# A change to a kernel

A Trainium2 kernel in raw Bass. Each change is traced through the code before it is run; then its result is given, and at the end why.

## The inputs

The reference program's inputs, by name, type and shape:

~~~text
x: float32 [8, 112, 512]
ctx_2048: float32 [8, 375, 512]
L0_attn_W_K: float32 [16, 128, 512]
L0_attn_W_Q: float32 [16, 128, 512]
L0_attn_W_V: float32 [16, 128, 512]
L0_attn_W_O: float32 [512, 2048]
L0_xattn_Wq: float32 [512, 512]
L0_xattn_Wk: float32 [512, 512]
L0_xattn_Wv: float32 [512, 512]
L0_ffn_gate_w: float32 [8, 512]
L0_ffn_expert_gate: float32 [8, 352, 512]
L0_ffn_expert_up: float32 [8, 352, 512]
L0_ffn_expert_down: float32 [8, 512, 352]
L0_ffn_shared_gate: float32 [704, 512]
L0_ffn_shared_up: float32 [704, 512]
L0_ffn_shared_down: float32 [512, 704]
~~~

## The kernel

This version passes the check below. Parts that the changes do not touch are left out, as marked.

~~~python
from contextlib import ExitStack
import concourse.bass as bass
from concourse import mybir
F32 = mybir.dt.float32
F32R = mybir.dt.float32r
U32 = mybir.dt.uint32
ALU = mybir.AluOpType
ACT = mybir.ActivationFunctionType
X = mybir.AxisListType.X
NB, T, D, NT = 8, 112, 512, 896
HT = NT // 2
KC = 4
NH, DH = 16, 128
# ... lines 14 to 20 stand in the diff
    def needs(self, *tokens):
        for t in tokens:
            if t is None:
                continue
            if isinstance(t, list):
                self.needs(*t)
                continue
            key, sem, value = t
            if self.met.get(key, 0) < value:
                self.met[key] = value
                self.ops.append(("wait", sem, value))
    def __call__(self, fn, *tokens, inc=True):
        self.needs(*tokens)
        if inc:
            self.n += 1
            self.ops.append(("do", fn, self.sem))
# ... lines 37 to 39 left out
    def load(self, fn, lane, *tokens):
        self.needs(*tokens)
        lane[2] += 16
        self.ops.append(("dma", fn, lane[1]))
        return (lane[0], lane[1], lane[2])
    def last(self):
        return (self.name, self.sem, self.n) if self.n else None
    def play(self, eng):
        for kind, a, b in self.ops:
            if kind == "wait":
                eng.wait_ge(a, b)
            elif kind == "dma":
                a(eng).then_inc(b, 16)
            elif b is None:
# ... lines 54 to 60 stand in the diff
        top = nc.sbuf_usable_end & ~31
        def sb(name, shape, dt):
            n = 4
            for s in shape[1:]:
                n *= s
            t = nc.alloc_sbuf_tensor_at(name, shape, dt, offset=place[0])
            place[0] += n + 31 & ~31
            assert place[0] <= top, (name, place[0], top)
            return t
        banks = [stack.enter_context(nc.psum_tensor(f"bank{i}", [128, 512], F32)) for i in range(8)]
        def queue(name):
            return Queue(name, stack.enter_context(nc.semaphore("q_" + name)))
        pe, act, dve, pool, sp = (queue(n) for n in ("pe", "act", "dve", "pool", "sp"))
        def lane(name):
            return [name, stack.enter_context(nc.semaphore("d_" + name)), 0]
        def mm(out, w, m, start, stop, *needs, inc=False):
            return pe(lambda e: e.matmul(out, w, m, start=start, stop=stop), *needs, inc=inc)
        def mm3(out, w, m, first, last, *needs, inc=False):
            mm(out, w[0], m[0], first, False, *needs)
            mm(out, w[1], m[0], False, False)
            return mm(out, w[0], m[1], False, last, inc=inc)
        def tr(out, in_, idn, *needs, inc=False):
            return pe(lambda e: e.transpose(out, in_, idn), *needs, inc=inc)
        def copy_act(out, in_, *needs):
            return act(lambda e: e.activation(out, in_, ACT.Copy), *needs)
        def copy_dve(out, in_, *needs):
            return dve(lambda e: e.tensor_copy(out, in_), *needs)
        def tt(q, out, a, b, op, *needs):
            return q(lambda e: e.tensor_tensor(out, a, b, op), *needs)
        def split(out, src, *needs, lo=None):
            th = copy_act(out[0], src, *needs)
            return tt(lo or dve, out[1], src, out[0].bitcast(F32), ALU.subtract, th)
        def pair(name, shape):
            return sb(name + "_hi", shape, F32R), sb(name + "_lo", shape, F32R)
        def at(p, *idx):
            return p[0].__getitem__(idx), p[1].__getitem__(idx)
        ident = sb("ident", [128, 128], F32)
        xs = sb("xs", [T, NB, D], F32)
        xT = pair("xT", [128, KC, NT])
        st = sb("st", [128, NB, 6], F32)
        mv = sb("mv", [128, NB, 2], F32)
        ve = sb("ve", [128, NB], F32)
        rstd = sb("rstd", [128, NB], F32)
# ... lines 104 to 110 stand in the diff
            return act(lambda e: e.activation(y, y, ACT.Exp, scale=-0.5), t)
        def rsqrt_end(y, v, tmp, t, *free):
            t = dve(lambda e: e.scalar_tensor_tensor(tmp, y, -0.5, y, ALU.mult, ALU.mult), t, *free)
            t = tt(dve, tmp, tmp, v, ALU.mult, t)
            return dve(lambda e: e.scalar_tensor_tensor(y, tmp, 1.5, y, ALU.add, ALU.mult), t)
# ... lines 116 to 120 left out
        def ln_stats(rows, j, R, *needs):
            t = dve(lambda e: e.bn_stats(st[0:R, j, :], rows), *needs)
# ... lines 123 to 131 left out
        def ln_turn(i, t, R, bank, free, x_free, at0):
            for k in range(KC):
                tp = tr(bank[:, k * R:(k + 1) * R], xn[i][0:R, k * 128:(k + 1) * 128], ident[0:R, 0:R],
                        t, t_id, free, inc=k == KC - 1)
            xn_free[i] = tp
            to = at(xT, slice(None), slice(None), slice(at0, at0 + R))
            src = bank[:, 0:KC * R].rearrange("p (k t) -> p k t", k=KC)
# ... lines 139 to 152 left out
        wv = pair("wv", [128, KC, 256])
        wo_f = sb("wo_f", [128, 2, D], F32)
        wo = pair("wo", [128, 2, D])
# ... lines 156 to 158 left out
        pp = [sb(f"pp{i}", [T, 4, T], F32) for i in range(2)]
        pt = [sb(f"pt{i}", [T, 4 * T], F32) for i in range(2)]
        zT = pair("zT", [128, 2, NT])
        nm = [sb(f"nm{i}", [T, 4], F32) for i in range(2)]
        rs = [sb(f"rs{i}", [T, 4], F32) for i in range(2)]
        rc = [sb(f"rc{i}", [T, 4], F32) for i in range(2)]
        end_a = place[0]
        ctx = [pair(f"ctx{i}", [128, KC, MS]) for i in range(2)]
        start_p = place[0]
        assert start_p <= top - 32768
        place[0] = top - 32768
        wkv = pair("wkv", [128, KC, 2, D])
# ... lines 171 to 177 stand in the diff
        pj_free, s_free, tb_free = [None] * 4, [None] * 2, [None] * 2
        n_pj = [0]
        def pj_next():
            i = n_pj[0] % 4
            n_pj[0] += 1
            return i
        ISQ = 1.0 / float(DH) ** 0.5
        def prep_wqk(h, free):
            i = h % 2
            t = sp.load(lambda e: e.dma_start(wqk_f[i][:, :, :], wqk_d[h]), l_wqk[i], wqk_stage[i])
            t = split(at(wqk[i], slice(None)), wqk_f[i][:, :, :], t, free, lo=pool)
# ... lines 189 to 205 left out
        for j in range(4):
            t_x.append(sp.load(lambda e, j=j: e.dma_start(xa[:, j, :], x_d[j]), l_x[j]))
            if j == 0:
                t_id = sp.load(lambda e: e.dma_start(ident[:, :], ident_d), l_c)
        t_xT = [None] * NA
        t_rs = {}
# ... lines 212 to 217 stand in the diff
        t_wvp = prep_wv(0, None)
        for j in range(NA):
            t_rs[j] = ln_stats(xa[:, j, :], j, 128, t_x[j])
            t_rs[j] = rsqrt_start(rstd[:, j:j + 1], ve[:, j:j + 1], t_rs[j])
            if j >= 1:
                norm_first(j - 1)
        norm_first(NA - 1)
        t_mask = sp.load(lambda e: e.dma_start(mask[:, :], mask_d), l_m)
# ... lines 226 to 263 left out
        def scores(h):
            q = qk[h % 2]
            for g in range(2):
# ... lines 267 to 276 left out
                for c in range(4):
                    t_sm[g] = act(lambda e, g=g, c=c: e.activation(
                        pp[g][:, c, :], sm[g][:, c, :], ACT.Exp, bias=nm[g][:, c:c + 1], scale=ISQ,
                        accum_out=rs[g][:, c:c + 1]), t, t_pt_pe[g])
# ... lines 281 to 286 left out
        def transpose_p(h):
            for g in range(2):
                for c in range(4):
                    t = tr(TB[g][0:T, c * T:(c + 1) * T], pp[g][:, c, :], ident[0:T, 0:T], t_pn[g], tb_free[g],
                           inc=c == 3)
# ... lines 292 to 319 left out
        def prep_wkv(k, stage):
            t = sp.load(lambda e: e.dma_start(wv_f[:, :, :].rearrange("p a n -> p (a n)"),
                                              wkv_d[:, k * 1024:(k + 1) * 1024]), l_wx, stage)
            t_wkv.append(split(at(wkv, slice(None), k), wv_f[:, :, :].rearrange("p (a b) n -> p a (b n)", a=2),
                               t, lo=pool))
        l_cx = [lane("cx0"), lane("cx1")]
# ... lines 326 to 329 left out
        normalise(0)
        for h in range(NH):
            if h + 1 < NH:
                project_qk(h + 1)
            if h + 2 < NH:
# ... lines 335 to 340 stand in the diff
            if h + 1 < NH:
                scores(h + 1)
            weighted_v(h)
            if h + 1 < NH:
                normalise(h + 1)
            if h == NH - 2:
                t_wqx = sp.load(lambda e: e.dma_start(wqx_f[:, :, :].rearrange("p a n -> p (a n)"), wqx_d), l_wq, wqk_stage)
            if h == NH - 1:
                prep_wkv(3, t_wkv[-1])
                for m in range(2):
                    f = wo_f[:, :, :].rearrange("p a n -> p (a n)")[:, m * 512:m * 512 + 500]
                    t = sp.load(lambda e, f=f, m=m: e.dma_start(f, ctx_d[0, m].rearrange("p a n -> p (a n)")),
# ... lines 353 to 372 left out
        done_a = [q.last() for q in (pe, act, dve, pool)]
        xn_use[0] = 1
        NU = 2 * NB
        place[0] = start_p
        def sbl(name, shape, dt):
            n = 4
            for s in shape[1:]:
                n *= s
            n = n + 31 & ~31
            for region in regions:
                if region[0] + n <= region[1]:
                    t = nc.alloc_sbuf_tensor_at(name, shape, dt, offset=region[0])
                    region[0] += n
                    return t
            raise AssertionError((name, regions))
# ... lines 388 to 397 left out
        kk = [sbl(f"kk{i}", [MS, XH, 4, 16], F32R) for i in range(2)]
        ctx += [pairl(f"ctx{i}", [128, KC, MS]) for i in (2, 3)]
        ctx_f = [sbl(f"ctx_f{i}", [128, KC, MS], F32) for i in range(2)]
        ee = [sbl(f"ee{i}", [MS, 4 * T], F32) for i in range(3)]
        ep += [pairl(f"ep{i}", [MS, 4 * T]) for i in (4, 5)]
        oo = [sbl(f"oo{i}", [VW, 4 * T], F32) for i in range(2)]
        kn = [sbl(f"kn{i}", [MS, 256], F32) for i in range(2)]
        ss = [sbl(f"ss{i}", [MS, XH], F32) for i in range(2)]
        rr = [sbl(f"rr{i}", [MS, XH], F32) for i in range(2)]
        rq = [sbl(f"rq{i}", [MS, XH], F32) for i in range(2)]
        zz = sbl("zz", [T, 4, 16], F32)
# ... lines 409 to 424 stand in the diff
            pool(lambda e, i=i: e.memset(vb[i][:, :, :, 32:33].bitcast(F32), 1.0), done_a)
            t_one = pool(lambda e, i=i: e.memset(vb[i][:, :, :, 33:34].bitcast(F32), 0.0), done_a)
        t_zero = [dve(lambda e, i=i: e.memset(qT[i][:, :, :, :].bitcast(F32), 0.0), done_a) for i in range(2)]
        KB, SX, AB, TX = banks[0:2], banks[2:5], banks[5], banks[6:8]
        kb_free, sx_free, tx_free = pj_free[0:2], [pj_free[2], pj_free[3], s_free[0]], list(tb_free)
        ab_free = s_free[1]
        n_kb, n_sx, n_tx, n_ep = [0], [0], [0], [0]
        def turn(c, n):
            i = c[0] % n
            c[0] += 1
            return i
# ... lines 436 to 468 left out
        def rows_square(u, m):
            i, r, R, t = rows[u, m]
            src = KB[i][0:R, 0:256]
# ... lines 472 to 477 left out
        def rows_sum(u, m):
            i, r, R, t, t_s, t_v = rows[u, m]
# ... lines 480 to 486 left out
        def rows_root(u, m):
            i, r, R, t = rows[u, m][0:4]
# ... lines 489 to 491 left out
        def rows_finish(u, m):
            i, r, R, t, t_s, t_v = rows[u, m]
# ... lines 494 to 501 left out
            row = kn[r][0:R, :].rearrange("p (h d) -> p h d", d=16)
            twice = row.unsqueeze(2).to_broadcast([R, XH, 2, 16])
            o = kk[r][0:R, :, :, :]
            if m == kx:
                hi, lo, first = o[:, :, 0:2, :], o[:, :, 2:4, :], o[:, :, 0, :]
# ... lines 507 to 512 left out
        def rows_turn(u, m):
            i, r, R, t = rows.pop((u, m))[0:4]
            s = kk[r][0:R, :, :, :].bitcast(F32).rearrange("p (g h) a d -> p g (h a d)", h=2)
            for c in range(2):
# ... lines 517 to 519 left out
                src = TX[i][:, 0:4 * R].rearrange("p (g t) -> p g t", g=4)
# ... lines 521 to 586 left out
        def out_add(u, q):
            nonlocal t_zz
            b, hf = u // 2, u % 2
            j, tp = outs.pop((u, q))
            o = SX[j][0:T, 0:4 * VW].rearrange("p (c w) -> p c w", w=VW)
            t0 = dve(lambda e: e.reciprocal(zc[:, :], o[:, :, 32]), tp, t_zz)
            t1 = dve(lambda e: e.tensor_reduce(zz[:, :, :], o[:, :, 0:32].rearrange("p c (a d) -> p c d a", a=2),
                                               X, ALU.add), tp, t_zz)
            sx_free[j] = t1
            t = tt(dve, zz[:, :, :], zz[:, :, :], zc[:, :].unsqueeze(2).to_broadcast([T, 4, 16]), ALU.mult, t0, t1)
            n = (hf * XH + 4 * q) * 16
            t_zz = t_row2[b] = tt(dve, xs[:, b, n:n + 64].rearrange("p (c d) -> p c d", d=16),
# ... lines 599 to 607 stand in the diff
                t_n2[b] = ln_stats(xs[:, b, :], b, T, t_rows[b], t_xa)
            elif part == 1:
                t_n2[b] = rsqrt_start(rstd[0:T, b:b + 1], ve[0:T, b:b + 1], t_n2[b])
            elif part == 2:
                t_n2[b] = ln_scale(xs[:, b, :], b, T, t_n2[b])
                t_ln[b] = t_n2[b][1]
            elif part == 3:
                j = turn(n_tx, 2)
                t_n2[b] = (j,) + ln_turn(*t_n2[b], T, TX[j], tx_free[j], done_a, b * T)
            else:
                j, *rest = t_n2[b]
                tx_free[j] = t_xT2[b] = ln_rest(*rest)
        def third_norm(b, part):
            if part == 0:
                t_n3[b] = ln_stats(xs[:, b, :], b, T, t_row2[b])
            elif part == 1:
                t_n3[b] = rsqrt_start(rstd[0:T, b:b + 1], ve[0:T, b:b + 1], t_n3[b])
            elif part == 2:
                t_n3[b] = ln_scale(xs[:, b, :], b, T, t_n3[b])
            elif part == 3:
                j = turn(n_tx, 2)
                t_n3[b] = (j,) + ln_turn(*t_n3[b], T, TX[j], tx_free[j], t_q_pe[b], b * T)
# ... lines 630 to 635 stand in the diff
                    rows_pe(*new)
            boundary = nxt and nxt[1] == 0
            if old:
                rows_turn(*old)
# ... lines 640 to 642 left out
            if norm and norm[2] == 1:
                norm[0](*norm[1:])
# ... lines 645 to 650 left out
            if norm and norm[2] == 3:
                norm[0](*norm[1:])
                norm[0](norm[1], 4)
            if nxt:
                score_split(*nxt)
            if not boundary:
                project()
            if prev:
                out_pe(*prev)
# ... lines 660 to 665 stand in the diff
                rows_square(*new)
                u, m = new
                if u % 2 and m in (0, 1):
                    load_ctx(u // 2 + 1, m + 1)
                if u % 2 and m == 2:
                    load_ctx(u // 2 + 2, 0)
            if quad:
                value_copy(*quad)
# ... lines 674 to 682 stand in the diff
        norms = {}
        for b in range(NB):
# ... lines 685 to 690 stand in the diff
        for s in range(-LEAD, 4 * NU):
            n = s + LEAD
            step(items[n], items[n - 1] if n else None, items[n - 2] if n > 1 else None, quads[s] if s >= 0 else None,
# ... lines 694 to 768 stand in the diff
                for k in range(KC):
# ... lines 770 to 814 stand in the diff
            block.scalar(act.play)
            block.vector(dve.play)
            block.tensor(pe.play)
def kernel(x, ctx_2048, L0_attn_W_K, L0_attn_W_Q, L0_attn_W_V, L0_attn_W_O, L0_xattn_Wq, L0_xattn_Wk, L0_xattn_Wv,
           L0_ffn_gate_w, L0_ffn_expert_gate, L0_ffn_expert_up, L0_ffn_expert_down, L0_ffn_shared_gate,
           L0_ffn_shared_up, L0_ffn_shared_down):
    import numpy as np
    import concourse.bacc as bacc
    from concourse.bass_utils import run_bass_kernel_spmd
    def c(a):
        return np.ascontiguousarray(a)
    def inner(a):
        a = np.asarray(a)
        a = np.swapaxes(a, -1, -2)
        a = a.reshape(a.shape[:-2] + (KC, 128, a.shape[-1]))
        return np.swapaxes(a, -2, -3)
    wk, wq, wv = (np.asarray(a) for a in (L0_attn_W_K, L0_attn_W_Q, L0_attn_W_V))
    wqk = inner(np.concatenate([wq, wk], axis=1))
    wvp = inner(wv.reshape(NH // 2, 2 * DH, D))
    wo = np.asarray(L0_attn_W_O).T.reshape(NH // 2, 2, DH, D).transpose(0, 2, 1, 3)
    ctx = inner(np.asarray(ctx_2048).reshape(NB, MC, MS, D))
    wcat = np.concatenate([np.asarray(L0_xattn_Wk), np.asarray(L0_xattn_Wv)], axis=0)
    wcat = wcat.reshape(2, XH, 16, 2, D).transpose(0, 3, 1, 2, 4).reshape(2 * 512, D)
# ... lines 838 to 859 stand in the diff
    out = nc.dram_tensor("out", (NB, T, D), F32, kind="ExternalOutput").ap()
    decoder_layer(nc, *args, out)
    r = run_bass_kernel_spmd(nc, [arrays], core_ids=[0])
    return r.results[0]["out"]
~~~

## The check

Each version is built for the chip and then run in the instruction-level simulator with its race detector on. The run must end, and the outputs must be finite and agree with the reference within bounds. A version can fail by a data race, a semaphore race, a deadlock, NaN or inf, wrong values, a read of memory that it has not written, or a refusal by the build. The simulator fills memory that was never written with NaN and refuses most reads of bytes that still belong to an earlier tile.

## Change 1, to the kernel above

~~~diff
--- before.py
+++ after.py
@@ -14,7 +14,12 @@
 M, MC, MS = 375, 3, 125
 XH = 16
 VW = 34
-NE, NI, NCH = 8, 352, 28
+NE, NI = 8, 352
+NS = 6
+BS = 256
+NBLK = (2 * NT + NE * (BS - 1)) // BS
+IC = ((0, 128), (128, 128), (256, 96))
+WE = KC * 2 * NI + 3 * D
 class Queue:
     def __init__(self, name, sem):
         self.name, self.sem, self.n, self.ops, self.met = name, sem, 0, [], {}
@@ -54,7 +59,8 @@
                 a(eng)
             else:
                 a(eng).then_inc(b, 1)
-def decoder_layer(nc, x_d, ctx_d, wqk_d, wv_d, wo_d, wqx_d, wkv_d, gw_d, moe_d, ident_d, mask_d, iota_d, out_d):
+def decoder_layer(nc, x_d, ctx_d, wqk_d, wv_d, wo_d, wqx_d, wkv_d, gw_d, moe_d, wexp_d, ident_d, mask_d, cst_d,
+                  out_d):
     stack = ExitStack()
     with stack:
         place = [nc.sbuf_base + 63 & ~63]
@@ -104,7 +110,13 @@
         rt = [sb(f"rt{i}", [128, 16], F32) for i in range(2)]
         epsc = sb("epsc", [128, 2], F32)
         xn = [sb("xn0", [128, D], F32)]
+        zt = sb("zt", [128, 128], F32)
+        w01 = sb("w01", [T, 2, NB], F32)
+        slot = sb("slot", [T, 2, NB], U32)
+        eid = sb("eid", [1, NBLK], U32)
         base = place[0]
+        slots_d = nc.dram_tensor("slots", (NBLK * BS, D), F32).ap()
+        y_d = nc.dram_tensor("slots_out", (NBLK * BS, D), F32).ap()
         act(lambda e: e.preload_act_table_set("natural_log_exp_and_others"), inc=False)
         def rsqrt_start(y, v, t, *free):
             t = act(lambda e: e.activation(y, v, ACT.Ln), t, *free)
@@ -171,7 +183,7 @@
         l_x = [lane(f"x{i}") for i in range(NA)]
         l_c, l_m = lane("ident"), lane("mask")
         l_wqk = [lane("wqk0"), lane("wqk1")]
-        l_wv, l_wo, l_wx, l_wq, l_g = (lane(n) for n in ("wv", "wo", "wx", "wq", "g"))
+        l_wv, l_wo, l_wx, l_wq, l_g, l_z = (lane(n) for n in ("wv", "wo", "wx", "wq", "g", "z"))
         wqk_stage = [None, None]
         wv_stage = wo_stage = None
         PJ, SB_, TB = banks[0:4], banks[4:6], banks[6:8]
@@ -212,6 +224,7 @@
         def norm_first(j):
             tb_free[j % 2] = t_xT[j] = ln_rest(*ln_turn(*ln_scale(xa[:, j, :], j, 128, t_rs[j]), 128, TB[j % 2],
                                                        tb_free[j % 2], None, 128 * j))
+        t_zt = pool(lambda e: e.memset(zt[:, :], 0.0))
         t_wqk[0] = prep_wqk(0, None)
         for j in range(4, NA):
             t_x.append(sp.load(lambda e, j=j: e.dma_start(xa[:, j, :], x_d[j]), l_x[j]))
@@ -335,6 +348,10 @@
                 t_wqk[h + 2] = prep_wqk(h + 2, t_pj[h])
             if h % 2 == 0 and h + 2 < NH:
                 t_wvp = prep_wv(h // 2 + 1, t_vpe)
+            if h == 4:
+                t_clear = sp.load(lambda e: e.dma_start(
+                    slots_d.rearrange("(p r) (c d) -> p (r c) d", p=128, d=128),
+                    zt[:, :].unsqueeze(1).to_broadcast([128, NBLK * BS // 32, 128])), l_z, t_zt)
             if h >= 13:
                 prep_wkv(h - 13, t_wkv[-1] if t_wkv else wv_stage)
             transpose_p(h)
@@ -409,16 +426,8 @@
         zc = sbl("zc", [T, 4], F32)
         gw_f = sbl("gw_f", [128, KC, NE], F32)
         gw = pairl("gw", [128, KC, NE])
-        pr = sbl("pr", [T, NE], F32)
-        r1 = sbl("r1", [T, 4], F32)
-        mx8 = sbl("mx8", [T, 8], F32)
-        ix8 = sbl("ix8", [T, 8], U32)
-        ixf = sbl("ixf", [T, 8], F32)
-        w2 = sbl("w2", [T, 2], F32)
-        cm0 = sbl("cm0", [T, NE], F32)
-        cm1 = sbl("cm1", [T, NE], F32)
-        comb = sbl("comb", [T, NB, NE], F32)
-        iot = sbl("iot", [T, NE], F32)
+        lT = [sbl(f"lT{i}", [NE, T], F32) for i in range(2)]
+        lg = sbl("lg", [T, NB, NE], F32)
         t_one = None
         t_eps = pool(lambda e: e.memset(epsc[:, 0:1], 1e-6), done_a)
         for i in range(2):
@@ -599,9 +608,9 @@
                                   xs[:, b, n:n + 64].rearrange("p (c d) -> p c d", d=16), zz[:, :, :], ALU.add,
                                   t, t_row2[b], t_ln[b])
         t_ln = [None] * NB
-        t_xT2, t_xT3, t_comb = [None] * NB, [None] * NB, [None] * NB
+        t_xT2, t_xT3 = [None] * NB, [None] * NB
         t_q_pe = [None] * NB
-        t_rt = done_a
+        t_lT, t_lg = [done_a] * 2, [None] * NB
         t_n2, t_n3 = {}, {}
         def second_norm(b, part):
             if part == 0:
@@ -630,6 +639,18 @@
             else:
                 j, *rest = t_n3[b]
                 tx_free[j] = t_xT3[b] = ln_rest(*rest)
+        def gate(b, part):
+            i = b % 2
+            j = turn(n_tx, 2)
+            if part == 5:
+                for k in range(KC):
+                    t = mm3(TX[j][0:NE, 0:T], at(gw, slice(None), k, slice(None)),
+                            at(xT, slice(None), k, slice(b * T, (b + 1) * T)), k == 0, k == KC - 1,
+                            t_xT3[b], t_gw, tx_free[j], inc=k == KC - 1)
+                tx_free[j] = t_lg[b] = copy_act(lT[i][:, :], TX[j][0:NE, 0:T], t, t_lT[i])
+            else:
+                t = t_lT[i] = tr(TX[j][0:T, 0:NE], lT[i][:, :], ident[0:NE, 0:NE], t_lg[b], tx_free[j], inc=True)
+                tx_free[j] = t_lg[b] = copy_dve(lg[:, b, :], TX[j][0:T, 0:NE], t, done_a)
         def step(new, mid, old, quad, nxt, prev, norm):
             def project():
                 if new:
@@ -660,6 +681,8 @@
                 out_add(*prev)
             if norm and norm[2] in (0, 1):
                 norm[0](norm[1], 2 * norm[2])
+            if norm and norm[2] > 4:
+                norm[0](*norm[1:])
             if quad:
                 value_pe(*quad)
             if new:
@@ -674,9 +697,8 @@
         t_xa = t_xT[NA - 1]
         load_ctx(0, 2)
         load_ctx(1, 0)
-        t_iot = sp.load(lambda e: e.dma_start(gw_f[:, :, :], gw_d), l_g, done_a)
-        t_iot = sp.load(lambda e: e.dma_start(iot[:, :], iota_d), l_g, done_a)
-        t_gw = split(at(gw, slice(None)), gw_f[:, :, :], t_iot, done_a, lo=pool)
+        t_gw = sp.load(lambda e: e.dma_start(gw_f[:, :, :], gw_d), l_g, done_a)
+        t_gw = split(at(gw, slice(None)), gw_f[:, :, :], t_gw, done_a, lo=pool)
         items = [(0, 0), (0, 1), (0, 2), (0, kx)]
         items += [(u, m) for u in range(1, NU) for m in (kx, 0, 1, 2)] + [None] * 8
         quads = [(u, q) for u in range(NU) for q in range(4)] + [None]
@@ -685,6 +707,8 @@
             for i, part in enumerate((0, 1, 3)):
                 norms[8 * b - 1 + i] = (second_norm, b + 1, part) if b + 1 < NB else None
                 norms[8 * b + 10 + i] = (third_norm, b, part)
+            norms[8 * b + 13] = (gate, b, 5)
+            norms[8 * b + 14] = (gate, b, 6)
         for part in range(5):
             second_norm(0, part)
         LEAD = 6
@@ -694,75 +718,70 @@
                  quads[s + 1] if s >= -1 else None, quads[s - 1] if s >= 1 else None, norms.get(s))
         out_pe(NU - 1, 3)
         out_add(NU - 1, 3)
-        for part in range(5):
-            third_norm(NB - 1, part)
-        def route(b):
-            nonlocal t_rt
-            i = turn(n_kb, 2)
-            for k in range(KC):
-                t = mm3(KB[i][0:T, 0:NE], at(xT, slice(None), k, slice(b * T, (b + 1) * T)),
-                        at(gw, slice(None), k, slice(None)), k == 0, k == KC - 1, t_xT3[b], t_gw, kb_free[i],
-                        inc=k == KC - 1)
-            l = KB[i][0:T, 0:NE]
-            t = dve(lambda e: e.tensor_reduce(r1[:, 0:1], l, X, ALU.max, negate=True), t, t_rt)
-            t = act(lambda e: e.activation(pr[:, :], l, ACT.Exp, bias=r1[:, 0:1], accum_out=r1[:, 1:2]), t)
-            kb_free[i] = t
-            t = dve(lambda e: e.reciprocal(r1[:, 2:3], r1[:, 1:2]), t)
-            t = dve(lambda e: e.tensor_scalar(pr[:, :], pr[:, :], r1[:, 2:3], None, ALU.mult), t)
-            t = dve(lambda e: e.max(mx8[:, :], pr[:, :]), t)
-            t0 = dve(lambda e: e.max_index(ix8[:, :], mx8[:, :], pr[:, :]), t)
-            t0 = copy_dve(ixf[:, :], ix8[:, :], t0)
-            t = tt(dve, r1[:, 3:4], mx8[:, 0:1], mx8[:, 1:2], ALU.add, t)
-            t = dve(lambda e: e.tensor_scalar(r1[:, 3:4], r1[:, 3:4], 1e-20, None, ALU.add), t)
-            t = dve(lambda e: e.reciprocal(r1[:, 3:4], r1[:, 3:4]), t)
-            t = dve(lambda e: e.tensor_scalar(w2[:, :], mx8[:, 0:2], r1[:, 3:4], None, ALU.mult), t)
-            ta = dve(lambda e: e.tensor_scalar(cm0[:, :], iot[:, :], ixf[:, 0:1], w2[:, 0:1], ALU.is_equal, ALU.mult),
-                     t, t0, t_iot)
-            tb = dve(lambda e: e.tensor_scalar(cm1[:, :], iot[:, :], ixf[:, 1:2], w2[:, 1:2], ALU.is_equal, ALU.mult),
-                     t, t0)
-            t_rt = t_comb[b] = tt(dve, comb[:, b, :], cm0[:, :], cm1[:, :], ALU.add, ta, tb)
-        for b in range(NB):
-            route(b)
-        done_b = [q.last() for q in (pe, act, dve, pool)]
+        t_kv_end = kb_free + [pe.last()]
+        def over(name, shape, dt, offset):
+            n = 4
+            for d in shape[1:]:
+                n *= d
+            assert offset % 32 == 0 and offset + n <= top, (name, offset, n, top)
+            return nc.alloc_sbuf_tensor_at(name, shape, dt, offset=offset)
+        SC = KC * 256 + D
+        o = top - 32768
+        F = [None, over("F1", [128, WE], F32, o)]
+        sf = [over(f"sf{i}", [128, SC], F32, o + i * SC * 4) for i in range(2)]
+        o += WE * 4
+        S2 = [over(f"S2{n}", [128, SC], F32R, o + i * SC * 4) for i, n in enumerate(("hi", "lo"))]
+        assert o + 2 * SC * 4 <= top
         place[0] = base
-        bc = sb("bc", [128, NE, NT], F32)
-        we_f = [sb(f"we_f{i}", [128, 1536], F32) for i in range(2)]
+        F[0] = sb("F0", [128, WE], F32)
+        E, EW = [], []
+        for i in range(2):
+            EW.append(place[0])
+            E.append(pair(f"E{i}", [128, WE]))
+        ring = []
+        for n in range(2):
+            o = EW[1 - n]
+            ring.append([S2] + [[over(f"S{n}{i}{k}", [128, SC], F32R, o + (2 * i + k) * SC * 4) for k in range(2)]
+                                for i in range(2)])
+        xg = [sb(f"xg{i}", [128, 2, D], F32) for i in range(2)]
+        xgT = pair("xgT", [128, KC, BS])
         sg = [sb(f"sg{i}", [128, HT], F32) for i in range(2)]
         hh = [sb(f"hh{i}", [128, HT], F32) for i in range(2)]
+        o = place[0]
         hs = [pair(f"hs{i}", [128, HT]) for i in range(2)]
-        yo = [sb(f"yo{i}", [T, D], F32) for i in range(2)]
-        cmc = sb("cmc", [T, NB, NE], F32)
-        we = [pair(f"we{i}", [128, 1536]) for i in range(4)]
-        AC, GU = banks[0:4], banks[4:8]
-        ac_free, gu_free = [done_b] * 4, [done_b] * 4
+        hT = [over(f"hT{i}", [128, 3, BS], F32R, o + i * 3 * BS * 4) for i in range(2)]
+        yg = [sb(f"yg{i}", [128, D], F32) for i in range(4)]
+        tab = sb("tab", [T, 2 * T + NE + NE * NE + NBLK * NE], F32)
+        small = {}
+        for n, w in (("pr", 64), ("p2", 64), ("eq", 64), ("oh0", 64), ("oh1", 64), ("oc", 64), ("sc", 64),
+                     ("le", NBLK * NE), ("cum", 72), ("mx", 8), ("m1", 8), ("m2", 8), ("f", 8), ("n", 8), ("cb", 8),
+                     ("fs", 16)):
+            small[n] = sb("t_" + n, [T, w], F32)
+        assert place[0] <= top - 32768
+        l_sf, l_F = [lane("sf0"), lane("sf1")], [lane("F0"), lane("F1")]
+        l_xg = [lane("xg0"), lane("xg1")]
+        l_yg, l_yo = [lane(f"yg{i}") for i in range(4)], [lane(f"yo{i}") for i in range(4)]
+        l_out, l_tab = lane("out"), lane("tab")
+        GU, AC = [banks[0], banks[1], banks[6], banks[7]], banks[2:6]
+        gu_free = [kb_free[0], kb_free[1], None, None]
         n_gu = [0]
-        t_cmc = copy_dve(cmc[:, :, :], comb[:, :, :], done_b)
-        for e_ in range(NE):
-            for n in range(2):
-                i = turn(n_gu, 4)
-                for c in range(4):
-                    b = 4 * n + c
-                    t = mm(GU[i][:, c * T:(c + 1) * T], cmc[:, b, e_:e_ + 1].to_broadcast([T, 128]), ident[0:T, 0:T],
-                           True, True, t_cmc, gu_free[i], inc=c == 3)
-                gu_free[i] = t_bc = copy_act(bc[:, e_, n * HT:(n + 1) * HT], GU[i][:, 0:HT], t)
-        l_we = [lane("we0"), lane("we1")]
-        l_out = [lane("out0"), lane("out1")]
-        we_stage = [done_b, done_b]
-        we_free = [done_b] * 4
-        t_bcs = act.last()
-        def load_chunk(s):
-            c = s % NCH
-            i, j = s % 2, s % 4
-            t = sp.load(lambda e: e.dma_start(we_f[i][:, :], moe_d[c]), l_we[i], we_stage[i])
-            t = copy_act(we[j][0][:, :], we_f[i][:, :], t, we_free[j])
-            we_stage[i] = tt(pool, we[j][1][:, :], we_f[i][:, :], we[j][0][:, :].bitcast(F32), ALU.subtract, t)
-            return we_stage[i]
-        sg_free, hh_free, hs_free = [done_b] * 2, [done_b] * 2, [done_b] * 2
-        yo_free = [done_b] * 2
-        t_we = {i: load_chunk(i) for i in range(3)}
-        t_hs = {}
-        def up(s):
-            n, c, w = s // NCH, s % NCH, we[s % 4]
+        sf_free = [t_kv_end, t_kv_end]
+        slot_free = [t_kv_end, None, None]
+        t_we, t_hs = {}, {}
+        hs_free = [None, None]
+        sg_free, hh_free = [None, None], [None, None]
+        t_up = {}
+        def chunk(n, c, *needs):
+            i, j = c % 2, c % 3
+            w = ring[n][j]
+            t = sp.load(lambda e: e.dma_start(sf[i][:, :], moe_d[c]), l_sf[i], sf_free[i])
+            t = copy_act(w[0][:, :], sf[i][:, :], t, slot_free[j], *needs)
+            m = 1024
+            ta = tt(pool, w[1][:, 0:m], sf[i][:, 0:m], w[0][:, 0:m].bitcast(F32), ALU.subtract, t)
+            tb = tt(dve, w[1][:, m:], sf[i][:, m:], w[0][:, m:].bitcast(F32), ALU.subtract, t)
+            sf_free[i] = t_we[n, c] = [ta, tb]
+        def up_pe(n, c):
+            w = ring[n][c % 3]
             i = [turn(n_gu, 4), turn(n_gu, 4)]
             tg = []
             for a in range(2):
@@ -770,45 +789,286 @@
                     o = k * 256 + a * 128
                     t = mm3(GU[i[a]][:, 0:HT], at(w, slice(None), slice(o, o + 128)),
                             at(xT, slice(None), k, slice(n * HT, n * HT + HT)), k == 0, k == KC - 1,
-                            t_we[s], t_xT3, gu_free[i[a]], inc=k == KC - 1)
+                            t_we[n, c], t_xT3[4 * n:4 * n + 4], gu_free[i[a]], inc=k == KC - 1)
                 tg.append(t)
-            j = s % 2
+            t_up[n, c] = (i, tg)
+        def up_act(n, c):
+            i, tg = t_up.pop((n, c))
+            j = c % 2
             t = act(lambda e: e.activation(sg[j][:, :], GU[i[0]][:, 0:HT], ACT.Silu), tg[0], sg_free[j])
             gu_free[i[0]] = t
             t = tt(dve, hh[j][:, :], sg[j][:, :], GU[i[1]][:, 0:HT], ALU.mult, t, tg[1], hh_free[j])
             gu_free[i[1]] = sg_free[j] = t
-            r = 0
-            while r < 128 and c * 128 + r < NE * NI:
-                x_ = (c * 128 + r) // NI
-                z = min(128, (x_ + 1) * NI - c * 128)
-                z = min(z, r + 32 if r in (32, 96) else r + 64 if r == 64 else 128)
-                tm = tt(dve, hh[j][r:z, :], hh[j][r:z, :], bc[r:z, x_, n * HT:(n + 1) * HT], ALU.mult, t, t_bcs)
-                r = z
-            t = [t, dve.last()]
-            hh_free[j] = t_hs[s] = split(at(hs[j], slice(None), slice(None)), hh[j][:, :], t, hs_free[j])
-        t_end = []
-        def down(s):
-            n, c, w = s // NCH, s % NCH, we[s % 4]
-            j = s % 2
+            hh_free[j] = t_hs[n, c] = split(at(hs[j], slice(None), slice(None)), hh[j][:, :], t, hs_free[j])
+        def down(n, c):
+            w = ring[n][c % 3]
+            j = c % 2
             for b in range(4):
                 t = mm3(AC[b][0:T, :], at(hs[j], slice(None), slice(b * T, (b + 1) * T)),
-                        at(w, slice(None), slice(1024, 1536)), c == 0, c == NCH - 1, t_hs[s], ac_free[b], inc=True)
-                if c == NCH - 1:
-                    y = b % 2
-                    bb = 4 * n + b
-                    ac_free[b] = tt(dve, yo[y][:, :], xs[:, bb, :], AC[b][0:T, :], ALU.add, t, yo_free[y])
-                    yo_free[y] = sp.load(lambda e, y=y, bb=bb: e.dma_start(out_d[bb], yo[y][:, :]), l_out[y], ac_free[b])
-                    t_end.append(yo_free[y])
-            hs_free[j] = t
-            we_free[s % 4] = t
-        for s in range(2 * NCH + 1):
-            if s < 2 * NCH:
-                up(s)
-            if s >= 1:
-                down(s - 1)
-                if s + 2 < 2 * NCH:
-                    t_we[s + 2] = load_chunk(s + 2)
-        sp.needs(*t_end)
+                        at(w, slice(None), slice(1024, 1536)), c == 0, c == NS - 1, t_hs[n, c], ac_free[b], inc=True)
+                if c == NS - 1:
+                    t_ac[4 * n + b] = t
+            hs_free[j] = slot_free[c % 3] = t
+        t_ac = [None] * NB
+        chunk(0, 0)
+        up_pe(0, 0)
+        for part in range(4):
+            third_norm(NB - 1, part)
+        third_norm(NB - 1, 4)
+        gate(NB - 1, 5)
+        gate(NB - 1, 6)
+        done_b = [q.last() for q in (pe, act, dve, pool)]
+        ac_free = [done_b] * 4
+        gu_free[2:4] = [done_b] * 2
+        slot_free[1:3] = [done_b] * 2
+        hs_free = [done_b] * 2
+        sg_free, hh_free = [done_b] * 2, [done_b] * 2
+        t_tab = sp.load(lambda e: e.dma_start(tab[:, 0:T], cst_d[:, 0:T]), l_tab, done_b)
+        t_tab = sp.load(lambda e: e.dma_start(tab[:, 2 * T:], cst_d[:, T:]), l_tab, done_b)
+        t_ones = pool(lambda e: e.memset(tab[:, T:2 * T], 1.0), done_b)
+        t_c0 = pool(lambda e: e.memset(small["cum"][:, 0:NE], 0.0), done_b)
+        chunk(0, 1)
+        up_act(0, 0)
+        up_pe(0, 1)
+        chunk(0, 2)
+        def m3(name):
+            return small[name][:, 0:64].rearrange("p (b e) -> p b e", e=NE)
+        def v(name):
+            return small[name][:, 0:8]
+        def each(ap):
+            return ap.unsqueeze(2).to_broadcast([T, NB, NE])
+        def reduce(out, in_, op, *needs):
+            return dve(lambda e: e.tensor_reduce(out, in_, X, op), *needs)
+        pr, p2, eq, oh, oc, sc = m3("pr"), m3("p2"), m3("eq"), [m3("oh0"), m3("oh1")], m3("oc"), m3("sc")
+        o = 2 * T
+        rev = tab[:, o:o + NE].unsqueeze(1).to_broadcast([T, NB, NE])
+        upto = tab[:, o + NE:o + NE + NE * NE].rearrange("p (e f) -> p e f", f=NE)
+        numbers = tab[0:1, o + NE + NE * NE:].rearrange("p (j e) -> p j e", e=NE)
+        t = reduce(v("mx"), lg[:, :, :], ALU.max, t_lg, done_b)
+        t = tt(dve, pr, lg[:, :, :], each(v("mx")), ALU.subtract, t)
+        t = act(lambda e: e.activation(pr, pr, ACT.Exp), t)
+        t = reduce(v("mx"), pr, ALU.add, t)
+        t = dve(lambda e: e.reciprocal(v("mx"), v("mx")), t)
+        t_p = tt(dve, pr, pr, each(v("mx")), ALU.mult, t)
+        def largest(src, m, k, t):
+            t = t_m = reduce(m, src, ALU.max, t)
+            t = tt(dve, eq, src, each(m), ALU.is_equal, t)
+            t = tt(dve, eq, eq, rev, ALU.mult, t, t_tab)
+            t = reduce(v("f"), eq, ALU.max, t)
+            return t_m, tt(dve, oh[k], each(v("f")), rev, ALU.is_equal, t)
+        t_m1, t0 = largest(pr, v("m1"), 0, t_p)
+        t = dve(lambda e: e.scalar_tensor_tensor(p2, oh[0], -2.0, pr, ALU.mult, ALU.add), t0)
+        t_m2, t1 = largest(p2, v("m2"), 1, t)
+        t_oc = t = tt(dve, oc, oh[0], oh[1], ALU.add, t0, t1)
+        cum = small["cum"][:, :].rearrange("p (b e) -> p b e", e=NE)
+        for b in range(NB):
+            t = tt(dve, cum[:, b + 1, :], cum[:, b, :], oc[:, b, :], ALU.add, t, t_c0)
+        t_cum = t
+        down(0, 0)
+        up_act(0, 1)
+        up_pe(0, 2)
+        R = turn(n_gu, 4)
+        cnt = GU[R][0:T, 64:72]
+        mm(GU[R][0:T, 0:64], tab[:, 0:T], small["oc"][:, :], True, False, t_oc, t_tab, gu_free[R])
+        mm(GU[R][0:T, 0:64], tab[:, T:2 * T], small["cum"][:, 0:64], False, True, t_cum, t_ones)
+        t_rank = mm(cnt, tab[:, T:2 * T], small["cum"][:, 64:72], True, True, inc=True)
+        chunk(0, 3)
+        t = dve(lambda e: e.scalar_tensor_tensor(v("f"), v("m1"), 1e-20, v("m2"), ALU.add, ALU.add), t_m1, t_m2, t1)
+        t = dve(lambda e: e.reciprocal(v("f"), v("f")), t)
+        ta = tt(dve, w01[:, 0, :], v("m1"), v("f"), ALU.mult, t)
+        t_w01 = [ta, tt(dve, w01[:, 1, :], v("m2"), v("f"), ALU.mult, t)]
+        t = dve(lambda e: e.tensor_scalar(v("n"), cnt, 0.0, None, ALU.is_gt), t_rank)
+        for i in range(1, -(-NT // BS)):
+            t = dve(lambda e, i=i: e.scalar_tensor_tensor(v("n"), cnt, float(i * BS), v("n"), ALU.is_gt, ALU.add), t)
+        t = t_nb = tt(dve, sc, small["n"][:, 0:8].unsqueeze(1).to_broadcast([T, NE, NE]), upto, ALU.mult, t)
+        t = reduce(v("cb"), sc, ALU.add, t)
+        le = small["le"][0:1, :].rearrange("p (j e) -> p j e", e=NE)
+        t_le = tt(dve, le, small["cb"][0:1, 0:8].unsqueeze(1).to_broadcast([1, NBLK, NE]), numbers, ALU.is_le, t)
+        t_le = reduce(small["fs"][0:1, 0:NBLK], le, ALU.add, t_le)
+        t_eid = dve(lambda e: e.tensor_scalar(eid[:, :], small["fs"][0:1, 0:NBLK], float(NE - 1), None, ALU.min), t_le)
+        t = tt(dve, v("cb"), v("cb"), v("n"), ALU.subtract, t, t_le)
+        t = dve(lambda e: e.scalar_tensor_tensor(p2, small["cb"][:, 0:8].unsqueeze(1).to_broadcast([T, NB, NE]),
+                                                 float(BS), GU[R][0:T, 0:64].rearrange("p (b e) -> p b e", e=NE),
+                                                 ALU.mult, ALU.add), t)
+        gu_free[R] = t
+        t_slot = [t_eid]
+        for k in range(2):
+            ts = tt(dve, sc if k else eq, oh[k], p2, ALU.mult, t)
+            t_slot.append(reduce(small["fs"][:, 8 * k:8 * k + 8], sc if k else eq, ALU.add, ts, t_eid))
+        t_slot = copy_dve(slot[:, :, :], small["fs"][:, :].rearrange("p (k b) -> p k b", k=2), t_slot)
+        yg_free = [done_b] * 4
+        t_rowsx = None
+        for b in range(NB):
+            i = b % 4
+            t = dve(lambda e, i=i, b=b: e.tensor_scalar(yg[i][0:T, :], xs[:, b, :], mv[0:T, b, 0:1], rstd[0:T, b:b + 1],
+                                                        ALU.subtract, ALU.mult), yg_free[i], done_b)
+            t_rowsx = t
+            for k in range(2):
+                yg_free[i] = pool.load(lambda e, i=i, b=b, k=k: e.indirect_dma_start(
+                    slots_d, bass.IndirectOffsetOnAxis(ap=slot[:, k, b:b + 1], axis=0), yg[i][0:T, :], None),
+                    l_yg[i], t, t_slot, t_clear)
+        t_scatter = list(yg_free)
+        F_free = [done_b, None]
+        E_free = [done_b, None]
+        t_F, t_E = {}, {}
+        PIECE = WE // 4
+        def expert_load(j):
+            def go(e):
+                r = e.value_load(eid[0:1, j:j + 1], min_val=0, max_val=NE - 1)
+                return e.dma_start(F[j % 2][:, :], wexp_d[bass.DynSlice(r, 1), :, :].rearrange("o p n -> (o p) n"))
+            if j < NBLK:
+                t_F[j] = sp.load(go, l_F[j % 2], t_eid, F_free[j % 2])
+                t_E[j] = []
+        def expert_split(j, p):
+            if j >= NBLK:
+                return
+            i = j % 2
+            z = slice(p * PIECE, (p + 1) * PIECE)
+            t = copy_act(E[i][0][:, z], F[i][:, z], t_F[j], E_free[i])
+            t_E[j].append(tt(pool if p % 2 else dve, E[i][1][:, z], F[i][:, z], E[i][0][:, z].bitcast(F32),
+                             ALU.subtract, t))
+            if p == 3:
+                F_free[i] = list(t_E[j])
+        xg_free = [done_b, done_b]
+        xgT_free = done_b
+        t_xg = {}
+        t_xgT = None
+        def rows_load(j):
+            if j < NBLK:
+                t_xg[j] = sp.load(lambda e: e.dma_start(
+                    xg[j % 2][:, :, :], slots_d[j * BS:(j + 1) * BS, :].rearrange("(c p) d -> p c d", p=128)),
+                    l_xg[j % 2], t_scatter, xg_free[j % 2])
+        expert_load(0)
+        down(0, 1)
+        up_act(0, 2)
+        up_pe(0, 3)
+        chunk(0, 4)
+        down(0, 2)
+        up_act(0, 3)
+        up_pe(0, 4)
+        chunk(0, 5)
+        F_free[1] = list(sf_free)
+        expert_load(1)
+        down(0, 3)
+        up_act(0, 4)
+        expert_split(0, 0)
+        expert_split(0, 1)
+        up_pe(0, 5)
+        down(0, 4)
+        up_act(0, 5)
+        expert_split(0, 2)
+        expert_split(0, 3)
+        rows_load(0)
+        rows_load(1)
+        down(0, 5)
+        E_free[1] = [slot_free[1], slot_free[2]]
+        t_xs = [None] * NB
+        for b in range(4):
+            ac_free[b] = t_xs[b] = tt(dve, xs[:, b, :], xs[:, b, :], AC[b][0:T, :], ALU.add, t_ac[b], t_rowsx)
+        def turn_x(j):
+            nonlocal t_xgT, xgT_free
+            if j >= NBLK:
+                return
+            t_h = []
+            for c in range(2):
+                for k in range(KC):
+                    t = tr(AC[2 + c][:, k * 128:(k + 1) * 128], xg[j % 2][:, c, k * 128:(k + 1) * 128], ident[:, :],
+                           t_xg[j], ac_free[2 + c], inc=k == KC - 1)
+                xg_free[j % 2] = t
+                src = AC[2 + c][:, :].rearrange("p (k t) -> p k t", k=KC)
+                to = at(xgT, slice(None), slice(None), slice(c * 128, c * 128 + 128))
+                ac_free[2 + c] = split(to, src, t, xgT_free)
+                t_h.append(ac_free[2 + c])
+            t_xgT = t_h
+        yo_free = list(yg_free)
+        hT_free = [list(hs_free)]
+        t_y = []
+        hb_free = [list(sg_free) + list(hh_free) for _ in range(2)]
+        def block(j):
+            nonlocal xgT_free
+            w = E[j % 2]
+            t_hT = []
+            for i, (o, n) in enumerate(IC):
+                g = turn(n_gu, 4)
+                for a in range(2):
+                    for k in range(KC):
+                        z = k * 2 * NI + a * NI + o
+                        t = mm3(GU[g][0:n, a * BS:(a + 1) * BS], at(w, slice(None), slice(z, z + n)),
+                                at(xgT, slice(None), k, slice(None)), k == 0, k == KC - 1, t_E[j], t_xgT, gu_free[g],
+                                inc=k == KC - 1)
+                q = i % 2
+                s_, h_ = sg[q][0:n, 0:BS], hh[q][0:n, 0:BS]
+                ta = act(lambda e, s_=s_, g=g, n=n: e.activation(s_, GU[g][0:n, 0:BS], ACT.Silu), t, hb_free[q])
+                ta = gu_free[g] = tt(dve, h_, s_, GU[g][0:n, BS:2 * BS], ALU.mult, ta, hb_free[q])
+                ta = split((hT[0][0:n, i, :], hT[1][0:n, i, :]), h_, ta, hT_free[0])
+                hb_free[q] = ta
+                t_hT.append(ta)
+                expert_split(j + 1, i)
+            xgT_free = t
+            turn_x(j + 1)
+            expert_split(j + 1, 3)
+            expert_load(j + 2)
+            for c in range(2):
+                for i, (o, n) in enumerate(IC):
+                    z = KC * 2 * NI + i * D
+                    t = mm3(AC[c][:, :], (hT[0][0:n, i, c * 128:c * 128 + 128], hT[1][0:n, i, c * 128:c * 128 + 128]),
+                            (w[0][0:n, z:z + D], w[1][0:n, z:z + D]), i == 0, i == 2, t_hT, ac_free[c], inc=i == 2)
+                y = (2 * j + c) % 4
+                ac_free[c] = copy_act(yg[y][:, :], AC[c][:, :], t, yo_free[y])
+                yo_free[y] = sp.load(lambda e, y=y, c=c: e.dma_start(
+                    y_d[j * BS + c * 128:j * BS + c * 128 + 128, :], yg[y][:, :]), l_yo[y], ac_free[c])
+            rows_load(j + 2)
+            hT_free[0] = t
+            E_free[j % 2] = t
+        turn_x(0)
+        for j in range(NBLK):
+            if j == NBLK - 1:
+                assert j % 2 == 1
+                sf_free = [list(F_free[1])] * 2
+                slot_free[1:3] = [E_free[0]] * 2
+                chunk(1, 0)
+                chunk(1, 1)
+            block(j)
+        t_wrote = list(yo_free)
+        yg_free = list(yo_free)
+        hs_free = [hT_free[0]] * 2
+        sg_free, hh_free = [hb_free[0], hb_free[1]], [hb_free[0], hb_free[1]]
+        back = [(b, k) for b in (4, 5, 6, 7, 0, 1, 2, 3) for k in range(2)]
+        t_back = {}
+        def gather(n):
+            b, k = back[n]
+            i = n % 4
+            t_back[n] = pool.load(lambda e: e.indirect_dma_start(
+                yg[i][0:T, :], None, y_d, bass.IndirectOffsetOnAxis(ap=slot[:, k, b:b + 1], axis=0)),
+                l_yg[i], t_wrote, yg_free[i])
+        t_end = []
+        def add_back(n):
+            b, k = back[n]
+            i = n % 4
+            yg_free[i] = t_xs[b] = dve(lambda e: e.scalar_tensor_tensor(
+                xs[:, b, :], yg[i][0:T, :], w01[:, k, b:b + 1], xs[:, b, :], ALU.mult, ALU.add),
+                t_back[n], t_xs[b], t_w01, t_rowsx)
+            if k and b < 4:
+                t_end.append(sp.load(lambda e: e.dma_start(out_d[b], xs[:, b, :]), l_out, t_xs[b]))
+        up_pe(1, 0)
+        up_act(1, 0)
+        for c in range(1, NS):
+            if c + 1 < NS:
+                chunk(1, c + 1)
+            for n in range(4 * (c - 1), 4 * c):
+                if n < 16:
+                    gather(n)
+            up_pe(1, c)
+            down(1, c - 1)
+            up_act(1, c)
+            for n in range(4 * (c - 1), 4 * c):
+                if n < 16:
+                    add_back(n)
+        down(1, NS - 1)
+        for b in range(4, NB):
+            t = tt(dve, xs[:, b, :], xs[:, b, :], AC[b - 4][0:T, :], ALU.add, t_ac[b], t_xs[b])
+            t_end.append(sp.load(lambda e, b=b: e.dma_start(out_d[b], xs[:, b, :]), l_out, t))
+        sp.needs(t_end[-1])
         with nc.Block() as block:
             block.sync(sp.play)
             block.gpsimd(pool.play)
@@ -838,22 +1098,27 @@
     wkv = inner(wcat).reshape(128, KC * 1024)
     wqx = inner(L0_xattn_Wq).reshape(128, KC * D)
     gw = inner(L0_ffn_gate_w)
-    up = np.zeros((2, NCH * 128, D), np.float32)
-    n = NE * NI
-    for i, (a, b) in enumerate(((L0_ffn_expert_gate, L0_ffn_shared_gate), (L0_ffn_expert_up, L0_ffn_shared_up))):
-        up[i, :n] = np.asarray(a).reshape(n, D)
-        up[i, n:n + 2 * NI] = np.asarray(b)
-    dn = np.zeros((NCH * 128, D), np.float32)
-    dn[:n] = np.asarray(L0_ffn_expert_down).transpose(0, 2, 1).reshape(n, D)
-    dn[n:n + 2 * NI] = np.asarray(L0_ffn_shared_down).T
-    upc = inner(up.reshape(2, NCH, 128, D).transpose(1, 0, 2, 3).reshape(NCH, 256, D)).reshape(NCH, 128, KC * 256)
-    moe = np.concatenate([upc, dn.reshape(NCH, 128, D)], axis=2)
+    up = np.zeros((2, NS * 128, D), np.float32)
+    up[0, :2 * NI] = np.asarray(L0_ffn_shared_gate)
+    up[1, :2 * NI] = np.asarray(L0_ffn_shared_up)
+    dn = np.zeros((NS * 128, D), np.float32)
+    dn[:2 * NI] = np.asarray(L0_ffn_shared_down).T
+    upc = inner(up.reshape(2, NS, 128, D).transpose(1, 0, 2, 3).reshape(NS, 256, D)).reshape(NS, 128, KC * 256)
+    moe = np.concatenate([upc, dn.reshape(NS, 128, D)], axis=2)
+    eup = inner(np.concatenate([np.asarray(L0_ffn_expert_gate), np.asarray(L0_ffn_expert_up)], axis=1))
+    edn = np.zeros((NE, 3 * 128, D), np.float32)
+    edn[:, :NI] = np.asarray(L0_ffn_expert_down).transpose(0, 2, 1)
+    edn = edn.reshape(NE, 3, 128, D).transpose(0, 2, 1, 3).reshape(NE, 128, 3 * D)
+    wexp = np.concatenate([eup.reshape(NE, 128, KC * 2 * NI), edn], axis=2)
+    e = np.arange(NE)
+    row = np.concatenate([NE - e, (e[None, :] <= e[:, None]).reshape(-1), np.repeat(np.arange(NBLK), NE)])
+    cst = np.concatenate([np.triu(np.ones((T, T)), 1), np.tile(row, (T, 1))], axis=1).astype(np.float32)
     i = np.arange(T)
     arrays = {
         "x": c(x).reshape(7, 128, D), "ctx": c(ctx), "wqk": c(wqk), "wv": c(wvp), "wo": c(wo), "wqx": c(wqx), "wkv": c(wkv), "gw": c(gw),
-        "moe": c(moe), "ident": np.eye(128, dtype=np.float32),
+        "moe": c(moe), "wexp": c(wexp), "ident": np.eye(128, dtype=np.float32),
         "mask": np.where(i[:, None] >= i[None, :], 0.0, -1e10).astype(np.float32),
-        "iota": np.tile(np.arange(NE, dtype=np.float32), (T, 1)),
+        "cst": c(cst),
     }
     nc = bacc.Bacc("TRN2", target_bir_lowering=False, num_devices=1)
     args = [nc.dram_tensor(k, a.shape, mybir.dt.from_np(a.dtype), kind="ExternalInput").ap() for k, a in arrays.items()]
~~~

### Trace

1. The hunks in order.
 - Constants: `NS=6`, `BS=256`, `NBLK`, `IC`, `WE`.
 - The signature gains `wexp_d` and `cst_d`.
 - New low tiles `zt`, `w01`, `slot`, `eid`, and DRAM tensors `slots_d`, `y_d`.
 - Lane `z`, a memset of `zt`, and a clear of `slots_d` at `h == 4`.
 - The routing tiles are replaced by `lT[2]` [8,112] and `lg` [112,8,8].
 - `gate(b, 5)` and `gate(b, 6)` run on the TX banks, scheduled at steps 8b+13 and 8b+14 for b below 7; for b = 7 they are called after the loop.
 - The dense expert tail becomes a shared-expert ring (`chunk`, `up_pe`, `up_act`, `down`), routing, scatter, 14 expert blocks, gather and `add_back`.
 - The host packs `moe`, `wexp` and `cst`.

2. Constants. `NBLK` is (1792 + 8·255)//256 = 3832//256 = 14. The worst sum of ceil(n_e/256) is also 14, so every slot exists. `WE` = 2816 + 1536 = 4352 floats, or 17408 bytes. The `cst` row is 112+8+64+112 = 296 wide; `tab` takes 0:112 and then 408−224 = 184 columns, which is 296−112. The widths agree.

3. Clear of `slots_d`. The destination has 3584 rows, so p=128, r=28, c=4, and the middle dim is 112. The source count `NBLK * BS // 32` is 112. The DMA waits `t_zt`, and the scatters wait `t_clear`. Padding rows are therefore zero rather than unwritten.

4. Space.
 - Low tiles: 512+16384+28672+192+64+32+32+128+32+2048+512+64+64+64 = 48800.
 - Tail: F0 17408, E 69632, xg 8192, xgT 8192, sg 3584, hh 3584, hs 7168, yg 8192, tab 1632, small tiles 1792+448+288+192+64 = 2784. The sum is 130368.
 - The end is 179168 above the aligned SBUF base, against `top - 32768`. With 208 KiB usable that limit is 180224, leaving 1056 bytes for the base. The exact base and end are not printed, so no refusal follows from this.
 - At the top, F1 17408 + S2 12288 = 29696, under 32768. The two `sf` tiles take 12288 inside F1. `hT` takes 6144 of the 7168 bytes of `hs`.

5. `gate`, part 5, with b=0. Output `TX[j][0:NE, 0:T]` is [8,112], stationary `gw[:, k, :]` is [128,8], and moving `xT` is [128,112]. K is 128 on both sides, M=8 and N=112. It waits `t_xT3[0]`, `t_gw` and `tx_free[j]`. The copy into `lT[i]` [8,112] waits the last matmul and `t_lT[i]`. This part is legal.

6. `gate`, part 6: `tr(TX[j][0:T, 0:NE], lT[i][:, :], ident[0:T, 0:T], ...)`. Is the identity the right size? The Trainium skill's TensorE page states that a transpose is a matmul with the data as one operand and the identity as the other, `out = in.T @ identity`. Here `in` is `lT[i]`, allocated as `[NE, T]`, so it has 8 partitions and 112 columns. The contraction runs over 8 partitions, so the identity must be [8,8] to give [112,8]. The line passes [112,112]: contraction 8 against 112, and 112 moving columns against an output of 8.

7. Does the passing code use the helper so that a larger identity is trimmed? `tr` only forwards: `e.transpose(out, in_, idn)`. In `ln_turn` the input is `xn[i][0:R, ...]` and the identity is `ident[0:R, 0:R]`, matched to the input's partitions. In `transpose_p`, `pp[g][:, c, :]` has T partitions and the identity is `ident[0:T, 0:T]`, again matched. In the new `turn_x` the input has 128 partitions and gets `ident[:, :]`. Only `gate` takes the size from the output's partitions. Nothing trims it, so the operands disagree in both contraction and free size. That instruction is issued for every b, the first at step 14, and is emitted when `pe.play` runs during the build.

8. Remaining places: the early chunk. `chunk(0, 0)` writes `sf[0]` and `S2` in the old `wkv` bytes before `done_b`. `t_kv_end = kb_free + [pe.last()]` covers the PE's readers of `wkv`. GU banks 0 and 1 wait `kb_free`, while the late norm and gate use banks 6 and 7, so these do not meet.

9. `lg` is read after `done_b` while new tiles are written over old regions. `regions` and the placement lines are left out, so an overlap cannot be decided here.

10. Rank matmuls. The start on `[0:T, 0:64]`, the accumulation, and then a start on columns 64:72 of the same bank come in order. The last clears bits but leaves the finished ranks' data. `R` is 2 (bank 6): six turns precede it, giving 0,1,2,3,0,1, and `gu_free[2]` was set by `up_act(0, 1)`.

11. Semaphores with several DMAs. `l_tab` carries two, and its consumers wait the total of 32. Each `l_yg[i]` carries two scatters per row tile, and the writer waits the second's total. `l_out` is waited only at its final total through `t_end[-1]`. `l_yo[y]` has one in flight, because `copy_act(yg[y], ...)` waits `yo_free[y]`. No partial count is used.

12. Expert loop. Block 0 reads E0, whose four pieces wait `t_F[0]`. `expert_split(1, i)` writes E1 under `E_free[1]`, the last `down` of ring slots 1 and 2. A middle block reloads F only after `F_free`. At j=13, `chunk(1, 0)` and `chunk(1, 1)` use the idle F1, S2 and E0 under `F_free[1]` and `E_free[0]`. `t_wrote` covers the 28 `y_d` writes, seven per lane, before any gather.

13. Weighing. The space margin is small but not shown to fail, and the `lg` overlap rests on unseen lines. The transpose in `gate` part 6 is wrong on every schedule: an [8,112] input meets a [112,112] identity for a [112,8] output. It is met while instructions are emitted, ahead of any run. The forecast is a refusal by the build on mismatched transpose operands.

Verdict before the run: the build refuses it (chance of passing: 5 in 100).

### Result

The version passed the check.

## Why change 1 passed

A near version failed with a semaphore race:

~~~text
SemaphoreRace: SP (I-749) waits for semaphore $146 d_out >= 48, which can be met by SP (I-733) (incremented it to 48) and also by SP (I-743) (incremented it to 128): on hardware the wait may pass after either.
~~~

From that version to this one:

~~~diff
--- before.py
+++ after.py
@@ -1069,5 +1069,5 @@
             t = tt(dve, xs[:, b, :], xs[:, b, :], AC[b - 4][0:T, :], ALU.add, t_ac[b], t_xs[b])
             t_end.append(sp.load(lambda e, b=b: e.dma_start(out_d[b], xs[:, b, :]), l_out, t))
-        sp.needs(*t_end)
+        sp.needs(t_end[-1])
         with nc.Block() as block:
             block.sync(sp.play)
~~~

The likeliest place to break is the end of the kernel. Eight output DMAs share lane `l_out`: four in `add_back` (`if k and b < 4`) and four in the final loop. Each adds 16, so `d_out` ends at 8 × 16 = 128.

`sp.needs(t_end[-1])` waits for 128 alone. That value exists only when all eight have landed, so no subset of completions can meet it.

The near version's `sp.needs(*t_end)` walks the tokens in rising order, and `needs` emits a wait for every higher value: 16, 32, 48 and on to 128. The message names the wait for 48, met by I-733, which raised the count to 48, and also by I-743, which raised it to 128. Where the transfers counted are unordered, as I-733 and I-743 are here, a partial count cannot say which of them have landed. The rule comes from the message, and the Trainium skill's DMA page agrees: with two DMAs in flight on one semaphore, a partial count can be filled by the later one.

The gate transpose is legal too: `lT[i]` is [8,112] and is paired with `ident[0:NE, 0:NE]`, an [8,8] identity.

Neither version was run on a chip. The near version also ended on a wait for 128, so what its extra waits would harm there is not shown.

The trace in hindsight. Step 6 went wrong by misquoting. It gave the transpose as using `ident[0:T, 0:T]`, but the printed line is `tr(TX[j][0:T, 0:NE], lT[i][:, :], ident[0:NE, 0:NE], t_lg[b], tx_free[j], inc=True)`. The contraction is 8 on both sides and the output is [112,8], as that step's own rule asks.

Step 7 repeats the error in saying that `gate` takes the size from the output's partitions: it takes the input's, as `ln_turn` and `transpose_p` do. Step 13 rests the whole forecast on the same phantom mismatch. Reading the line again against `lT = [sbl(f"lT{i}", [NE, T], F32) for i in range(2)]` would have closed it before the run. The passing version does not have that fault.

Step 11 did reach the real risk and named `t_end[-1]` and the final total, but did not count the eight DMAs or say why a wait for an earlier token would race. The sums in steps 2, 4 and 10 recount correctly.

To carry over. When several DMAs share one semaphore, check for every wait on it that each increment it does not count is ordered after the wait or after the increments it counted. Before resting a refusal on an operand's shape, reread that operand in the printed line.
